# A change to a kernel

A Trainium2 kernel in Tile for eight cores. Each change is traced through the code before it is run; then its result is given, and at the end why.

## The kernel

This version passes the check below. Lines that stand in the diff are not repeated here, as marked.

~~~python
import concourse.bass as bass
import concourse.tile as tile
from concourse import mybir
BF = mybir.dt.bfloat16
F32 = mybir.dt.float32
I32 = mybir.dt.int32
ALU = mybir.AluOpType
ACTF = mybir.ActivationFunctionType
AX = mybir.AxisListType
ET = mybir.EngineType
GROUPS = [list(range(8))]
P = 128
EPS_LN = 1e-05
EPS_RMS = 1.1920929e-07
def input_shard_spec():
    return {"x": (("core_a", "core_b", "hbm"), None, None, None)}
def bc(ap, axis, n):
    shape = list(ap.shape)
    shape[axis] = n
    return ap.broadcast_to(shape)
def kernel(tc, ins, outs):
    nc = tc.nc
    out = outs[0]
    ins = {k: v.ap() if hasattr(v, "ap") else v for k, v in ins.items()}
    V, S, G, T = nc.vector, nc.scalar, nc.gpsimd, nc.tensor
    with (
        tc.sbuf_pool(name="cst", bufs=1) as cst,
        tc.sbuf_pool(name="wk", bufs=1) as wk,
        tc.psum_pool(name="ps", bufs=1) as ps,
    ):
        def sb(name, shape, dt=BF):
            return cst.tile(shape, dt, name=name)
        def bank(name, tag, dt=F32):
            return ps.tile([P, 512 if dt == F32 else 1024], dt, name=name, tag=tag)
        every = sb("every", [P, 8, 256])
# ... lines 36 to 65 stand in the diff
            G.iota(pi[:], pattern=[[0, 1]], base=0, channel_multiplier=1)
            ti = sb("ti", [P, 4], I32)
            G.iota(ti[:], pattern=[[1, 4]], base=128, channel_multiplier=-1)
            uq = sb("uq", [16, 128])
# ... lines 70 to 97 stand in the diff
            pif = sb("pif", [P, 1], F32)
            V.tensor_copy(pif[:], pi[:])
            ident = sb("ident", [P, P])
# ... lines 101 to 126 stand in the diff
                    wt = bank(f"warm{warm[0]}", tag)
                    warm[0] += 1
                    for _ in range(n):
                        T.matmul(wt[:, 0:cols], lhsT=zw[:, 0:128], rhs=zw[:, 0:cols], start=True, stop=True)
            def tr(dst, src, k):
# ... lines 132 to 139 stand in the diff
                    f0 = (c * 2 + ih) * 128
                    for t in range(2):
# ... lines 142 to 148 stand in the diff
            for ih in range(2):
                V.tensor_copy(xs2[ih][:].rearrange("p n i j -> p i n j"), xs[:, ih * 8:(ih + 1) * 8])
            for ih in range(2):
                px.append(bank(f"px{ih}", "DE"[ih], BF))
# ... lines 153 to 181 stand in the diff
            tr(pw[:, 0:16], uq[:], 16)
# ... lines 183 to 204 stand in the diff
            mm(pb[:, 32:48], flat(kr_r[:]), qrw[:])
            mm(pb[:, 48:64], av_r[:], woT)
            wb = bank("wb", "D")
            for kt in range(6):
# ... lines 209 to 308 stand in the diff
            pn = [wk.tile([P, 8, 16], BF, name=f"pn{g}") for g in range(2)]
# ... lines 310 to 317 stand in the diff
                V.tensor_tensor(pn[g][:], pe[g][:], bc(rd[g][:].unsqueeze(2), 2, 16), ALU.mult)
# ... lines 319 to 388 stand in the diff
                for j in range(4):
# ... lines 390 to 399 stand in the diff
            def combine(e):
# ... lines 401 to 418 stand in the diff
            inc = cc.remote_dma_broadcast_einops(every[:], osb[:], remote_sem=recv, repeat="R p f -> S p R f")
            cc.wait_inc(recv, inc, acquire=[every[:]])
        nc.sync.dma_start(
            out=out.rearrange("(r b) t d -> (b t) r d", r=8), in_=every[:],
        )
~~~

## The check

Each version is built for the chip and then run in the instruction-level simulator with its race detector on. The run must end, and the outputs must be finite and agree with the reference within bounds. A version can fail by a data race, a semaphore race, a deadlock, NaN or inf, wrong values, a read of memory that it has not written, or a refusal by the build. The simulator fills memory that was never written with NaN and refuses most reads of bytes that still belong to an earlier tile. Tile gives a tile its slot at its first write; tiles of one tag take their slots in the order in which the code first writes them, while other ready work may be reordered; a deadlock over slots is found when the kernel is built.

## Change 1, to the kernel above

~~~diff
--- before.py
+++ after.py
@@ -36,30 +36,27 @@
         osb = sb("osb", [P, 256])
         with tc.manual_schedule(engines={ET.PE, ET.DVE, ET.Activation, ET.Pool, ET.SP}):
             S.preload_act_table_set("natural_log_exp_and_others")
+            D = nc.sync
             tw = sb("tw", [P, 2, 768])
             xs = sb("xs", [96, 16, 4, 16])
             twv = ins["L0_tok_W"].rearrange("(t p) f -> p t f", p=P)
-            nc.sync.dma_start(out=tw[:, :, 0:256], in_=twv[:, :, 0:256])
+            D.dma_start(out=tw[:, :, 0:256], in_=twv[:, :, 0:256])
             S.dma_start(
                 out=xs[:].rearrange("p i n j -> p (i n j)"),
                 in_=ins["x"].rearrange("b c (n i) w -> (b c n) (i w)", i=16),
             )
-            nc.sync.dma_start(out=tw[:, :, 256:768], in_=twv[:, :, 256:768])
-            kr = sb("kr", [64, 16])
-            S.dma_start(out=kr[:], in_=ins["L0_attn_W_KR"])
-            qr = sb("qr", [64, 16])
-            nc.sync.dma_start(out=qr[:], in_=ins["L0_attn_W_QR"])
+            D.dma_start(out=tw[:, :, 256:768], in_=twv[:, :, 256:768])
             dkv = sb("dkv", [P, 2, 16])
             S.dma_start(out=dkv[:], in_=ins["L0_attn_W_DKV"].rearrange("(t p) d -> p t d", p=P))
-            wu = sb("wu", [P, 2, 1])
-            nc.sync.dma_start(out=wu[:], in_=ins["L0_ffn_Wu"].rearrange("(t p) o -> p t o", p=P))
-            b1r = sb("b1r", [32, 128])
-            nc.sync.dma_start(out=b1r[:], in_=ins["L0_ffn_b1"].rearrange("e (t f) -> (e t) f", f=128))
-            w1 = [sb(f"w1_{e}", [P, 2, 1024]) for e in range(4)]
-            w2 = [sb(f"w2_{e}", [P, 8, 256]) for e in range(4)]
-            for e in range(4):
-                nc.sync.dma_start(out=w1[e][:], in_=ins["L0_ffn_W1"][e].rearrange("(t p) f -> p t f", p=P))
-                nc.sync.dma_start(out=w2[e][:], in_=ins["L0_ffn_W2"][e].rearrange("(t p) d -> p t d", p=P))
+            dq = sb("dq", [P, 16])
+            D.dma_start(out=dq[:], in_=ins["L0_attn_W_DQ"])
+            posb = sb("posb", [17, 256])
+            S.dma_start(out=posb[0:16, :], in_=ins["L0_tok_pos_emb"])
+            D.dma_start(out=posb[16:17, :], in_=ins["L0_tok_b"].rearrange("(o f) -> o f", o=1))
+            kr = sb("kr", [64, 16])
+            D.dma_start(out=kr[:], in_=ins["L0_attn_W_KR"])
+            qr = sb("qr", [64, 16])
+            D.dma_start(out=qr[:], in_=ins["L0_attn_W_QR"])
             ji = sb("ji", [P, P], I32)
             G.iota(ji[:], pattern=[[1, P]], base=0, channel_multiplier=0)
             pi = sb("pi", [P, 1], I32)
@@ -70,28 +67,37 @@
             G.dma_start(out=uq[:], in_=ins["L0_attn_W_UQ"])
             ukv = sb("ukv", [32, 256])
             G.dma_start(out=ukv[:], in_=ins["L0_attn_W_UKV"])
-            dq = sb("dq", [P, 16])
-            G.dma_start(out=dq[:], in_=ins["L0_attn_W_DQ"])
-            posb = sb("posb", [17, 256])
-            G.dma_start(out=posb[0:16, :], in_=ins["L0_tok_pos_emb"])
-            G.dma_start(out=posb[16:17, :], in_=ins["L0_tok_b"].rearrange("(o f) -> o f", o=1))
-            wo = sb("wo", [16, 16])
-            G.dma_start(out=wo[:], in_=ins["L0_attn_W_O"])
             qw = sb("qw", [P, 16])
             G.dma_start(out=qw[:], in_=bc(ins["L0_attn_q_norm_w"].rearrange("(o f) -> o f", o=1), 0, P))
             kw = sb("kw", [P, 16])
             G.dma_start(out=kw[:], in_=bc(ins["L0_attn_k_norm_w"].rearrange("(o f) -> o f", o=1), 0, P))
+            wo = sb("wo", [16, 16])
+            G.dma_start(out=wo[:], in_=ins["L0_attn_W_O"])
+            w1 = [sb(f"w1_{e}", [P, 2, 1024]) for e in range(4)]
+            w2 = [sb(f"w2_{e}", [P, 8, 256]) for e in range(4)]
+            G.memset(w1[0][:, 0, 0:1], 0.0)
+            b1r = sb("b1r", [32, 128])
+            G.dma_start(out=b1r[:], in_=ins["L0_ffn_b1"].rearrange("e (t f) -> (e t) f", f=128))
+            wu = sb("wu", [P, 2, 1])
+            G.dma_start(out=wu[:], in_=ins["L0_ffn_Wu"].rearrange("(t p) o -> p t o", p=P))
             bu = sb("bu", [P, 1])
             G.dma_start(out=bu[:], in_=bc(ins["L0_ffn_bu"].rearrange("(o f) -> o f", o=1), 0, P))
             b2 = sb("b2", [4, 256])
             G.dma_start(out=b2[:], in_=ins["L0_ffn_b2"])
+            nbu = wk.tile([P, 1], F32, name="nbu")
+            G.tensor_scalar(nbu[:], bu[:], -1.0, 0.0, ALU.mult, ALU.add)
+            def load1(e):
+                D.dma_start(out=w1[e][:], in_=ins["L0_ffn_W1"][e].rearrange("(t p) f -> p t f", p=P))
+            def load2(e):
+                D.dma_start(out=w2[e][:], in_=ins["L0_ffn_W2"][e].rearrange("(t p) d -> p t d", p=P))
+            load1(0), load1(1), load2(0), load1(2), load2(1), load1(3), load2(2), load2(3)
             zw = sb("zw", [P, 512])
             V.memset(zw[:], 0.0)
             cen = sb("cen", [P, 2, 256])
             V.memset(cen[:], -1.0 / 256)
             tiny = sb("tiny", [P, P])
             V.memset(tiny[:], 16 * 2.0 ** -23 / 256)
-            ones = sb("ones", [P, P])
+            ones = sb("ones", [P, 1])
             V.memset(ones[:], 1.0 / 256)
             sel = sb("sel", [17, 8, 16])
             V.memset(sel[:], 1.0)
@@ -101,26 +107,18 @@
             V.tensor_scalar(ident[:], ji[:], pif[:], None, ALU.is_equal)
             for t in range(2):
                 V.tensor_add(cen[:, t, t * P:(t + 1) * P], cen[:, t, t * P:(t + 1) * P], ident[:])
-            V.tensor_copy(sel[0:16], bc(ident[0:16, 0:16].unsqueeze(1), 1, 8))
             pd = sb("pd", [P, 2], I32)
             V.tensor_scalar(pd[:, 0:1], pi[:], 4, None, ALU.arith_shift_right)
             V.tensor_scalar(pd[:, 1:2], pi[:], 15, None, ALU.bitwise_and)
+            jd = sb("jd", [P, P], I32)
+            V.tensor_scalar(jd[:], ji[:], 4, None, ALU.arith_shift_right)
             pdf = sb("pdf", [P, 2], F32)
             V.tensor_copy(pdf[:], pd[:])
-            jd = sb("jd", [P, P], I32)
-            V.tensor_scalar(jd[:], ji[:], 4, None, ALU.arith_shift_right)
+            V.tensor_copy(sel[0:16], bc(ident[0:16, 0:16].unsqueeze(1), 1, 8))
             bd = sb("bd", [P, P])
             V.tensor_scalar(bd[:], jd[:], pdf[:, 0:1], None, ALU.is_equal)
-            mneg = sb("mneg", [P, 16])
-            V.tensor_scalar(mneg[:], ji[:, 0:16], pdf[:, 1:2], -1e30, ALU.is_gt, ALU.mult)
-            tm = sb("tm", [P, 4], I32)
-            V.tensor_scalar(tm[:], ti[:], 3, None, ALU.bitwise_and)
-            thr4 = sb("thr4", [P, 4], F32)
-            V.tensor_scalar(thr4[:], tm[:], 0.25, None, ALU.mult)
-            inv = sb("inv", [P, 4], F32)
-            V.tensor_scalar(inv[:], tm[:], 1.0, None, ALU.add)
-            V.reciprocal(inv[:], inv[:])
             bdv = bd[:].rearrange("p (h q) -> p h q", h=8)
+            flat = lambda a: a.rearrange("p a b -> p (a b)")
             warm = [0]
             def dummy(n, cols=512, tag="G"):
                 if n:
@@ -132,8 +130,14 @@
                 T.transpose(dst, src, ident[0:k, 0:k])
             def mm(dst, l, r, start=True, stop=True):
                 T.matmul(dst, lhsT=l, rhs=r, start=start, stop=stop, skip_group_check=True)
-            dummy(7)
+            dq_r = sb("dq_r", [P, 8, 16])
+            S.copy(dq_r[:], bc(dq[:].unsqueeze(1), 1, 8))
+            dkv_r = sb("dkv_r", [P, 2, 8, 16])
+            S.copy(dkv_r[:], bc(dkv[:].unsqueeze(2), 2, 8))
+            kr_r = sb("kr_r", [64, 8, 16])
+            dummy(3)
             twT = [sb(f"twT{c}", [P, 2, 256]) for c in range(3)]
+            twTf = [flat(t[:]) for t in twT]
             def prep_w(c):
                 b = bank(f"pcw{c}", "ABC"[c])
                 for ih in range(2):
@@ -142,7 +146,7 @@
                         mm(b[:, ih * 256:(ih + 1) * 256], tw[:, t, f0:f0 + 128], cen[:, t, :], t == 0, t == 1)
                 return b
             pcw = [prep_w(0)]
-            V.tensor_copy(twT[0][:].rearrange("p a b -> p (a b)"), pcw[0][:])
+            S.copy(twTf[0], pcw[0][:])
             xs2 = [sb(f"xs2_{ih}", [96, 4, 8, 16]) for ih in range(2)]
             xT = [sb(f"xT{ih}", [P, 3, 128]) for ih in range(2)]
             px = []
@@ -153,29 +157,26 @@
                 pxv = px[ih][:, 0:384].rearrange("p (c j b n) -> p j b c n", c=3, j=4, b=8)
                 for nj in range(4):
                     tr(pxv[:, nj], xs2[ih][:, nj].rearrange("p i j -> p (i j)"), 96)
-            pxo = [px[ih][:, 0:384].rearrange("p (c j m) -> p c m j", c=3, j=4) for ih in range(2)]
-            V.tensor_copy(xT[0][:].rearrange("p c (m j) -> p c m j", j=4), pxo[0])
-            S.copy(xT[1][:].rearrange("p c (m j) -> p c m j", j=4), pxo[1])
             for c in (1, 2):
                 pcw.append(prep_w(c))
-            S.copy(twT[1][:].rearrange("p a b -> p (a b)"), pcw[1][:])
-            V.tensor_copy(twT[2][:].rearrange("p a b -> p (a b)"), pcw[2][:])
+            for ih in range(2):
+                V.tensor_copy(
+                    xT[ih][:].rearrange("p c (m j) -> p c m j", j=4),
+                    px[ih][:, 0:384].rearrange("p (c j m) -> p c m j", c=3, j=4),
+                )
+            S.copy(twTf[1], pcw[1][:])
             pst = sb("pst", [17, 6], F32)
             V.bn_stats(pst[:], posb[:])
             pmv = sb("pmv", [17, 2], F32)
             V.bn_aggr(pmv[:], pst[:])
+            qrw = sb("qrw", [64, 16])
+            V.tensor_mul(qrw[:], qr[:], qw[0:64, :])
             posc = sb("posc", [17, 256])
             V.tensor_scalar(posc[:], posb[:], pmv[:, 0:1], None, ALU.subtract)
             pmb = sb("pmb", [17, 1])
             V.tensor_copy(pmb[:], pmv[:, 0:1])
-            dq_r = sb("dq_r", [P, 8, 16])
-            G.tensor_copy(dq_r[:], bc(dq[:].unsqueeze(1), 1, 8))
-            dkv_r = sb("dkv_r", [P, 2, 8, 16])
-            G.tensor_copy(dkv_r[:], bc(dkv[:].unsqueeze(2), 2, 8))
-            kr_r = sb("kr_r", [64, 8, 16])
-            G.tensor_copy(kr_r[:], bc(kr[:].unsqueeze(1), 1, 8))
-            qrw = sb("qrw", [64, 16])
-            G.tensor_mul(qrw[:], qr[:], qw[0:64, :])
+            V.tensor_copy(twTf[2], pcw[2][:])
+            S.mul(kr_r[:], bc(kr[:].unsqueeze(1), 1, 8), 2.0 ** -9.5)
             qk4 = sb("qk4", [P, 16])
             V.scalar_tensor_tensor(qk4[:], qw[:], 4.0, kw[:], ALU.mult, ALU.mult)
             pw = bank("pw", "H", BF)
@@ -183,22 +184,18 @@
             tr(pw[:, 16:48], ukv[:, 0:128], 32)
             tr(pw[:, 48:80], ukv[:, 128:256], 32)
             tr(pw[0:16, 80:96], wo[:], 16)
-            tr(pw[:, 96:128], b1r[:], 32)
             wT = sb("wT", [P, 96])
             S.copy(wT[:, 0:80], pw[:, 0:80])
             S.copy(wT[0:16, 80:96], pw[0:16, 80:96])
-            b1T = sb("b1T", [P, 32], F32)
-            S.copy(b1T[:], pw[:, 96:128])
             uqT = wT[:, 0:16]
             ukvT = wT[:, 16:80].rearrange("p (t m) -> p t m", t=2)
             woT = wT[0:16, 80:96]
-            flat = lambda a: a.rearrange("p a b -> p (a b)")
             pa = bank("pa", "H")
             for t in range(2):
                 mm(pa[0:16, 0:128], ukvT[:, t, 16:32], flat(dkv_r[:, t]), t == 0, t == 1)
             av_r = sb("av_r", [16, 128])
-            S.copy(av_r[:], pa[0:16, 0:128])
-            pb = bank("pb", "F")
+            S.mul(av_r[:], pa[0:16, 0:128], 2.0 ** -9.5)
+            pb = bank("pb", "E")
             mm(pb[:, 0:16], flat(dq_r[:]), uqT)
             for t in range(2):
                 mm(pb[:, 16:32], flat(dkv_r[:, t]), ukvT[:, t, 0:16], t == 0, t == 1)
@@ -209,100 +206,119 @@
                 for t in range(2):
                     mm(wb[:, kt:kt + 1], tw[:, t, kt * 128:(kt + 1) * 128], ones[:, 0:1], t == 0, t == 1)
             pr = sb("pr", [P, 5, 16])
-            S.copy(flat(pr[:, 0:4]), pb[:, 0:64])
-            G.tensor_mul(pr[:, 4], pr[:, 1], qk4[:])
-            wbs = sb("wbs", [P, 6])
-            S.copy(wbs[:], wb[:, 0:6])
+            V.tensor_copy(flat(pr[:, 0:4]), pb[:, 0:64])
+            V.tensor_mul(pr[:, 4], pb[:, 16:32], qk4[:])
             abd = sb("abd", [P, 5, 8, 16])
             V.tensor_tensor(
                 abd[:], bc(pr[:].unsqueeze(2), 2, 8), bc(bdv.unsqueeze(1), 1, 5), ALU.mult
             )
             A = [flat(abd[:, i]) for i in range(5)]
-            hcT = [wk.tile([P, P], BF, name=f"hcT{g}") for g in range(2)]
+            wbs = sb("wbs", [P, 6])
+            S.copy(wbs[:], wb[:, 0:6])
+            hcT = wk.tile([P, 2, P], BF, name="hcT")
             selv = flat(sel[:])
             for g in range(2):
                 b = bank(f"hc{g}", "FG"[g])
-                mm(b[:, 0:128], posc[:, g * P:(g + 1) * P], selv, True, False)
                 for c in range(3):
                     for ih in range(2):
-                        mm(b[:, 0:128], twT[c][:, ih, g * P:(g + 1) * P], xT[ih][:, c], False, c == 2 and ih == 1)
+                        mm(b[:, 0:128], twT[c][:, ih, g * P:(g + 1) * P], xT[ih][:, c], c == 0 and ih == 0, False)
+                mm(b[:, 0:128], posc[:, g * P:(g + 1) * P], selv, False, True)
                 if g == 0:
-                    V.tensor_copy(hcT[0][:], b[:, 0:128])
+                    V.tensor_copy(hcT[:, 0], b[:, 0:128])
                 else:
-                    S.copy(hcT[1][:], b[:, 0:128])
+                    S.copy(hcT[:, 1], b[:, 0:128])
             sqh = wk.tile([P, 2, P], BF, name="sqh")
-            pqk, sq, ss, lns, rs = [], [], [], [], []
+            pqk, sq, ss, rs = [], [], [], []
             for g in range(2):
                 b = bank(f"pqk{g}", "AB"[g])
-                mm(b[:, 0:128], A[0], hcT[g][:])
-                mm(b[:, 128:256], A[1], hcT[g][:])
+                for i, a in enumerate((0, 1, 4)):
+                    mm(b[:, i * 128:(i + 1) * 128], A[a], hcT[:, g], i == 0, i == 2)
                 pqk.append(b)
-                V.tensor_mul(sqh[:, g], hcT[g][:], hcT[g][:])
-                s = wk.tile([P, 256], BF, name=f"sq{g}")
-                S.activation(s[:], b[:, 0:256], ACTF.Square)
-                sq.append(s)
-            for g in range(2):
+                V.tensor_mul(sqh[:, g], hcT[:, g], hcT[:, g])
+                sq.append(wk.tile([P, 256], BF, name=f"sq{g}"))
+            for g in range(2):
+                S.activation(sq[g][:], pqk[g][:, 0:256], ACTF.Square)
+            pH = [bank(f"pH{g}", "HG"[g]) for g in range(2)]
+            def embed(g):
+                d = pH[g][:, 0:128]
+                mm(d, selv, posc[:, g * P:(g + 1) * P], True, False)
+                for c in range(3):
+                    for ih in range(2):
+                        mm(d, xT[ih][:, c], twT[c][:, ih, g * P:(g + 1) * P], False, False)
+            def fill(n, cols=128):
+                for _ in range(n):
+                    mm(pH[0][:, 512 - cols:512], zw[:, 0:128], zw[:, 0:cols], False, False)
+            def norms(g):
                 b = bank(f"ss{g}", "CD"[g])
+                n = 3 - g
                 for gg in range(2):
-                    mm(b[:, 0:256].rearrange("p (a t) -> p a t", a=2), tiny[:], bc(sqh[:, gg].unsqueeze(1), 1, 2), gg == 0, False)
-                if g == 0:
-                    mm(b[:, 256:384], ones[:], sqh[:, 0], False, False)
-                    mm(b[:, 256:384], ones[:], sqh[:, 1], False, True)
+                    mm(
+                        b[:, 0:n * 128].rearrange("p (a t) -> p a t", a=n), tiny[:],
+                        bc(sqh[:, gg].unsqueeze(1), 1, n), gg == 0, False,
+                    )
                 mm(b[:, 0:256], bd[:], sq[g][:], False, True)
                 ss.append(b)
-            pH = bank("pH", "H")
-            mm(pH[:, 0:256], selv, posc[:], True, False)
-            mm(pH[:, 256:257], selv, pmb[:], False, False)
-            for c in range(3):
-                for ih in range(2):
-                    mm(pH[:, 0:256], xT[ih][:, c], twT[c][:, ih], False, False)
-                    mm(pH[:, 256:257], xT[ih][:, c], wbs[:, c * 2 + ih:c * 2 + ih + 1], False, False)
-            rr = wk.tile([P, P], BF, name="rr")
-            lr = wk.tile([P, P], F32, name="lr")
-            for g in range(2):
-                l = wk.tile([P, 256], F32, name=f"lns{g}")
-                r = wk.tile([P, 256], BF, name=f"rs{g}")
-                S.activation(l[:], ss[g][:, 0:256], ACTF.Ln, bias=16 * EPS_RMS * EPS_LN)
+            embed(0)
+            norms(0)
+            norms(1)
+            embed(1)
+            for g in range(2):
+                n = (3 - g) * 128
+                l = wk.tile([P, n], F32, name=f"lns{g}")
+                r = wk.tile([P, n], BF, name=f"rs{g}")
+                S.activation(l[:], ss[g][:, 0:n], ACTF.Ln, bias=16 * EPS_RMS * EPS_LN)
                 S.activation(r[:], l[:], ACTF.Exp, scale=-0.5)
                 rs.append(r)
-                if g == 0:
-                    S.activation(lr[:], ss[0][:, 256:384], ACTF.Ln, bias=EPS_LN)
-                    S.activation(rr[:], lr[:], ACTF.Exp, scale=-0.5)
-            pkv, kt, vv = [], [], []
+            rr = rs[0][:, 256:384]
+            mneg = sb("mneg", [P, 16])
+            V.tensor_scalar(mneg[:], ji[:, 0:16], pdf[:, 1:2], -1e30, ALU.is_gt, ALU.mult)
+            nident = sb("nident", [P, P])
+            V.tensor_scalar(nident[:], ident[:], -1.0, None, ALU.mult)
+            qk = [wk.tile([P, 2, P], BF, name=f"qk{g}") for g in range(2)]
             qe = [wk.tile([P, 8, 8, 16], BF, name=f"qe{g}") for g in range(2)]
-            pS = []
-            for g in range(2):
-                qh = wk.tile([P, 128], BF, name=f"qh{g}")
-                V.tensor_mul(qh[:], pqk[g][:, 0:128], rs[g][:, 0:128])
-                zk = wk.tile([P, 128], BF, name=f"zk{g}")
-                V.tensor_mul(zk[:], hcT[g][:], rs[g][:, 128:256])
-                zr = wk.tile([P, 128], BF, name=f"zr{g}")
-                V.tensor_mul(zr[:], hcT[g][:], rr[:])
+            zr = wk.tile([P, 2, P], BF, name="zr")
+            kt = [wk.tile([P, P], BF, name=f"kt{g}") for g in range(2)]
+            vv = [wk.tile([P, 8, 16], BF, name=f"vv{g}") for g in range(2)]
+            k1 = wk.tile([P, P], BF, name="k1")
+            def scale_qk(g):
+                V.tensor_mul(
+                    qk[g][:], pqk[g][:, 0:384].rearrange("p (a t) -> p a t", a=3)[:, 0:3:2],
+                    rs[g][:, 0:256].rearrange("p (a t) -> p a t", a=2),
+                )
+            def expand_q(g):
                 V.tensor_tensor(
-                    qe[g][:], bc(qh[:].rearrange("p (b q) -> p b q", b=8).unsqueeze(2), 2, 8),
+                    qe[g][:], bc(qk[g][:, 0].rearrange("p (b q) -> p b q", b=8).unsqueeze(2), 2, 8),
                     bc(bdv.unsqueeze(1), 1, 8), ALU.mult,
                 )
+            V.tensor_mul(zr[:], hcT[:], bc(rr.unsqueeze(1), 1, 2))
+            scale_qk(0)
+            expand_q(0)
+            scale_qk(1)
+            pkv = []
+            for g in range(2):
                 b = bank(f"pkv{g}", "EF"[g])
-                mm(b[:, 0:128], A[4], zk[:], True, False)
-                mm(b[:, 0:128], A[2], zr[:], False, True)
-                mm(b[:, 128:256], zr[:], A[3], False, True)
-                k = wk.tile([P, 128], BF, name=f"kt{g}")
-                S.copy(k[:], b[:, 0:128])
-                v = wk.tile([P, 8, 16], BF, name=f"vv{g}")
-                S.copy(flat(v[:]), b[:, 128:256])
-                kt.append(k)
-                vv.append(v)
-                sc = bank(f"pS{g}", "AB"[g])
+                mm(b[:, 0:128], A[2], zr[:, g], True, False)
+                mm(b[:, 128:256], zr[:, g], A[3], False, True)
+                S.copy(kt[g][:], b[:, 0:128])
+                pkv.append(b)
+            V.tensor_add(k1[:], qk[1][:, 1], kt[1][:])
+            expand_q(1)
+            for g in range(2):
+                S.copy(flat(vv[g][:]), pkv[g][:, 128:256])
+            pS = [bank(f"pS{g}", "AB"[g]) for g in range(2)]
+            for g in range(2):
                 mm(
-                    sc[:, 0:128].rearrange("p (b k) -> p b k", b=8), ident[:],
+                    pS[g][:, 0:128].rearrange("p (b k) -> p b k", b=8), ident[:],
                     bc(mneg[:].unsqueeze(1), 1, 8), True, False,
                 )
                 for bi in range(8):
-                    mm(sc[:, bi * 16:(bi + 1) * 16], flat(qe[g][:, bi]), k[:, bi * 16:(bi + 1) * 16], False, bi == 7)
-                pS.append(sc)
-            pn, pP, pte = [], [], []
-            mx = [wk.tile([P, 8], F32, name=f"mx{g}") for g in range(2)]
-            sd = [wk.tile([P, 8, 16], F32, name=f"sd{g}") for g in range(2)]
+                    c = slice(bi * 16, (bi + 1) * 16)
+                    if g == 0:
+                        mm(pS[g][:, c], flat(qe[g][:, bi]), kt[0][:, c], False, False)
+                        mm(pS[g][:, c], flat(qe[g][:, bi]), qk[0][:, 1, c], False, False)
+                    else:
+                        mm(pS[g][:, c], flat(qe[g][:, bi]), k1[:, c], False, False)
+            mx = [wk.tile([P, 8], BF, name=f"mx{g}") for g in range(2)]
             pe = [wk.tile([P, 8, 16], BF, name=f"pe{g}") for g in range(2)]
             sm = [wk.tile([P, 8], F32, name=f"sm{g}") for g in range(2)]
             rd = [wk.tile([P, 8], F32, name=f"rd{g}") for g in range(2)]
@@ -310,8 +326,9 @@
             sv = [pS[g][:, 0:128].rearrange("p (b k) -> p b k", b=8) for g in range(2)]
             for g in range(2):
                 V.tensor_reduce(mx[g][:], sv[g], AX.X, ALU.max)
-                V.tensor_tensor(sd[g][:], sv[g], bc(mx[g][:].unsqueeze(2), 2, 16), ALU.subtract)
-                S.activation(flat(pe[g][:]), flat(sd[g][:]), ACTF.Exp)
+                mm(sv[g], nident[:], bc(mx[g][:].unsqueeze(2), 2, 16), False, True)
+                S.activation(flat(pe[g][:]), pS[g][:, 0:128], ACTF.Exp)
+            pP = []
             for g in range(2):
                 V.tensor_reduce(sm[g][:], pe[g][:], AX.X, ALU.add)
                 V.reciprocal(rd[g][:], sm[g][:])
@@ -319,70 +336,94 @@
                 pt = bank(f"pP{g}", "CD"[g], BF)
                 tr(pt[:, 0:128], flat(pn[g][:]), P)
                 pP.append(pt)
-            for g in range(2):
-                pt = wk.tile([P, 8, 8, 16], BF, name=f"pte{g}")
+            st = wk.tile([P, 2, 6], F32, name="st")
+            xb = wk.tile([P, 2, P], BF, name="xb")
+            ptes = [wk.tile([P, 8, 8, 16], BF, name=f"pte{g}") for g in range(2)]
+            for g in range(2):
                 V.tensor_tensor(
-                    pt[:], bc(pP[g][:, 0:128].rearrange("p (h q) -> p h q", h=8).unsqueeze(2), 2, 8),
+                    ptes[g][:], bc(pP[g][:, 0:128].rearrange("p (h q) -> p h q", h=8).unsqueeze(2), 2, 8),
                     bc(bdv.unsqueeze(1), 1, 8), ALU.mult,
                 )
                 for h in range(8):
-                    c0 = g * 128 + h * 16
-                    mm(pH[:, c0:c0 + 16], flat(pt[:, h]), vv[g][:, h], False, g == 1 and h == 7)
-            st = wk.tile([P, 6], F32, name="st")
-            V.bn_stats(st[:], pH[:, 0:256])
+                    mm(pH[g][:, h * 16:(h + 1) * 16], flat(ptes[g][:, h]), vv[g][:, h], False, False)
+            S.copy(xb[:, 0], pH[0][:, 0:128])
+            for g in range(2):
+                V.bn_stats(st[:, g], pH[g][:, 0:128])
+            S.copy(xb[:, 1], pH[1][:, 0:128])
             mv = wk.tile([P, 2], F32, name="mv")
             V.bn_aggr(mv[:], st[:])
             l2 = wk.tile([P, 1], F32, name="l2")
             S.activation(l2[:], mv[:, 1:2], ACTF.Ln, bias=EPS_LN)
             r2 = wk.tile([P, 1], F32, name="r2")
             S.activation(r2[:], l2[:], ACTF.Exp, scale=-0.5)
-            xn = wk.tile([P, 256], BF, name="xn")
-            V.tensor_scalar(xn[:], pH[:, 0:256], mv[:, 0:1], r2[:], ALU.subtract, ALU.mult)
+            none = sb("none", [P, P])
+            V.memset(none[:], -1.0)
+            dr = wk.tile([P, 2, P], BF, name="dr")
+            V.tensor_scalar(dr[:, 0], ident[:], r2[:], None, ALU.mult)
+            V.tensor_scalar(dr[:, 1], ident[:], r2[:], mv[:, 0:1], ALU.mult, ALU.mult)
+            for g in range(2):
+                for c in range(3):
+                    for ih in range(2):
+                        k = c * 2 + ih
+                        mm(pH[g][:, 0:128], xT[ih][:, c], bc(wbs[:, k:k + 1], 1, 128), False, False)
+                mm(pH[g][:, 0:128], selv, bc(pmb[:], 1, 128), False, False)
             yT = []
             for g in range(2):
-                b = bank(f"pT{g}", "CD"[g], BF)
-                tr(b[:, 0:128], xn[:, g * P:(g + 1) * P], P)
+                b = bank(f"pT{g}", "EF"[g])
+                mm(b[:, 0:128], xb[:, g], dr[:, 0], True, False)
+                mm(b[:, 0:128], none[:], dr[:, 1], False, True)
                 y = wk.tile([P, P], BF, name=f"yT{g}")
                 (V.tensor_copy if g == 0 else S.copy)(y[:], b[:, 0:128])
                 yT.append(y)
-            mh = wk.tile([P, 1], F32, name="mh")
-            V.tensor_copy(mh[:], pH[:, 256:257])
-            acc = wk.tile([P, 256], F32, name="acc")
-            nbu = wk.tile([P, 1], F32, name="nbu")
-            G.tensor_scalar(nbu[:], bu[:], -1.0, 0.0, ALU.mult, ALU.add)
-            pu = bank("pu", "F")
+            pw2 = bank("pw2", "A", BF)
+            tr(pw2[:, 0:32], b1r[:], 32)
+            b1T = sb("b1T", [P, 32], F32)
+            V.tensor_copy(b1T[:], pw2[:, 0:32])
+            tm = sb("tm", [P, 4], I32)
+            V.tensor_scalar(tm[:], ti[:], 3, None, ALU.bitwise_and)
+            thr4 = sb("thr4", [P, 4], F32)
+            V.tensor_scalar(thr4[:], tm[:], 0.25, None, ALU.mult)
+            inv = sb("inv", [P, 4], F32)
+            V.tensor_scalar(inv[:], tm[:], 1.0, None, ALU.add)
+            V.reciprocal(inv[:], inv[:])
             eu = wk.tile([P, 1], F32, name="eu")
             u = wk.tile([P, 1], F32, name="u")
+            uinv = wk.tile([P, 4], F32, name="uinv")
             cf = wk.tile([P, 4], F32, name="cf")
             cfb = wk.tile([P, 4], BF, name="cfb")
             cT = wk.tile([4, 128], BF, name="cT")
-            def gate_a():
+            pu = pH[0][:, 200:201]
+            pc = pH[0][0:4, 256:384]
+            def gate_logit():
                 for g in range(2):
-                    mm(pu[:, 0:1], yT[g][:], wu[:, g, :], g == 0, g == 1)
-                S.activation(eu[:], pu[:, 0:1], ACTF.Exp, bias=nbu[:], scale=-1.0)
-                V.tensor_scalar(u[:], eu[:], 1.0, None, ALU.add)
-                V.reciprocal(u[:], u[:])
-                V.tensor_scalar(cf[:], thr4[:], u[:], u[:], ALU.is_lt, ALU.mult)
-                V.tensor_mul(cf[:], cf[:], inv[:])
-                V.tensor_copy(cfb[:], cf[:])
-            def gate_b():
-                pc = bank("pc", "F", BF)
-                tr(pc[0:4, 0:128], cfb[:], P)
-                S.copy(cT[:], pc[0:4, 0:128])
-            def gate_c():
-                pz = bank("pz", "F")
-                mm(pz[:, 0:256], cT[:], b2[:])
-                V.tensor_add(acc[:], acc[:], pz[:, 0:256])
+                    mm(pu, yT[g][:], wu[:, g, :], False, False)
+                S.activation(eu[:], pu, ACTF.Exp, bias=nbu[:], scale=-1.0)
+            def gate_weights(step):
+                if step == 0:
+                    V.tensor_scalar(u[:], eu[:], 1.0, None, ALU.add)
+                elif step == 1:
+                    V.reciprocal(u[:], u[:])
+                elif step == 2:
+                    V.tensor_scalar(uinv[:], inv[:], u[:], None, ALU.mult)
+                elif step == 3:
+                    V.scalar_tensor_tensor(cf[:], thr4[:], u[:], uinv[:], ALU.is_lt, ALU.mult)
+                    G.tensor_copy(cfb[:], cf[:])
+            def gate_bias():
+                mm(pc, cfb[:], ident[:], False, False)
+                S.copy(cT[:], pc)
+            def gate_bias2():
+                for g in range(2):
+                    mm(pH[g][:, 0:128], cT[:], b2[:, g * P:(g + 1) * P], False, True)
+            acc = wk.tile([P, 256], F32, name="acc")
             hT = [wk.tile([P, 8, 128], BF, name=f"hT{e}") for e in range(4)]
-            py = [bank(f"py{e}", "GH"[e % 2]) for e in range(2)]
-            ftags = "ABCDE"
+            py = [bank(f"py{e}", "EF"[e % 2]) for e in range(2)]
+            ftags = "BCDA"
             cnt = [0]
-            def ffn1(e, half):
-                fb = bank(f"fb{e}{half}", ftags[cnt[0] % 5])
+            def ffn1(e, half, hook=None):
+                fb = bank(f"fb{e}{half}", ftags[cnt[0] % 4])
                 cnt[0] += 1
                 for j in range(4):
                     f = half * 4 + j
-                    t = e * 8 + f
                     slot = fb[:, j * 128:(j + 1) * 128]
                     for g in range(2):
                         mm(slot, w1[e][:, g, f * 128:(f + 1) * 128], yT[g][:], g == 0, g == 1)
@@ -390,10 +431,12 @@
                     f = half * 4 + j
                     t = e * 8 + f
                     slot = fb[:, j * 128:(j + 1) * 128]
-                    if j % 2 == 1:
+                    if half:
                         S.activation(hT[e][:, f, :], slot, ACTF.Relu, bias=b1T[:, t:t + 1])
                     else:
                         V.tensor_scalar(hT[e][:, f, :], slot, b1T[:, t:t + 1], 0.0, ALU.add, ALU.max)
+                        if hook is not None:
+                            hook(j)
             def ffn2(e, half):
                 for f in range(half * 4, half * 4 + 4):
                     mm(py[e % 2][:, 0:256], hT[e][:, f, :], w2[e][:, f, :], f == 0, f == 7)
@@ -401,18 +444,20 @@
                 dst = osb if e == 3 else acc
                 V.scalar_tensor_tensor(dst[:], py[e % 2][:, 0:256], cf[:, e:e + 1], acc[:], ALU.mult, ALU.add)
             ffn1(0, 0)
-            S.activation(acc[:], pH[:, 0:256], ACTF.Identity, bias=mh[:])
             ffn1(0, 1)
-            gate_a()
-            ffn1(1, 0)
-            gate_b()
+            gate_logit()
+            ffn1(1, 0, gate_weights)
             ffn1(1, 1)
-            gate_c()
+            gate_bias()
             for e in range(4):
                 for half in range(2):
                     ffn2(e, half)
                     if e < 2:
                         ffn1(e + 2, half)
+                    if e == 0 and half == 0:
+                        gate_bias2()
+                        for g in range(2):
+                            S.copy(acc[:, g * P:(g + 1) * P], pH[g][:, 0:128])
                 combine(e)
         with tc.collective(replica_groups=GROUPS, shared_outs=[every[:]], sems=1) as cc:
             (recv,) = cc.sems
~~~

### Trace

1. The hunks in order.
- Loads: `D = nc.sync`. `dq`, `posb`, `kr` and `qr` move between queues; `b1r` and `wu` go to `G`. A `G.memset(w1[0][:, 0, 0:1], 0.0)` precedes `load1(0)`. `nbu` moves up and `ones` shrinks to [P,1].
- Constants: `jd`, `sel`, `flat` reordered; `mneg`, `tm`, `thr4`, `inv` moved later. `dq_r` and `dkv_r` go to `S`.
- Weights: `twTf` copies move; `kr_r` and `av_r` gain 2.0 ** -9.5; `pb` moves from tag F to E; the `b1r` transpose moves to `pw2` (tag A).
- Embedding and QK: one `hcT` [P,2,P]; `pqk` gets three column blocks; `pH` becomes two banks, H and G; `norms` uses three or two blocks.
- Attention: `k1`, the `mx` subtraction by `nident`, output into `pH[g]`.
- Tail: LN by `dr`, gate inside `pH[0]`, `py` on E/F, FFN tags BCDA.

2. Are the moved loads in place before their readers? `dq` is written by `D` before `S.copy(dq_r...)`, `posb` by two DMAs on disjoint rows before `bn_stats`, and `kr` before `S.mul(kr_r...)`. `b1r` is loaded on `G` long before `tr(pw2[:, 0:32], b1r[:], 32)`. The new memset and `load1(0)` write the same bytes, so the load waits for the memset and then overwrites it. The Trainium skill's DMA page ties casting to GpSimd; weights already went over `nc.sync` into BF tiles, and `dq`/`posb` come from the same input set. The dtypes are not printed, but nothing printed distinguishes these two.

3. Can a tag deadlock under a fixed engine order? This needs a later tile of a tag first written before the earlier tile's last access in program order.
- A: `pcw0` (read by `S.copy(twTf[0]...)`), `pqk0` (last read `scale_qk(0)`), `pS0` (last read Exp), `pw2` (read into `b1T`), then `fb11`, `fb31`.
- B: `pcw1`, `pqk1` (last read `scale_qk(1)`, before `pS`), `pS1`, `fb00`, `fb20`.
- C: `pcw2`, `ss0`, `pP0`, `fb01`, `fb21`. D: `px0`, `wb`, `ss1`, `pP1`, `fb10`, `fb30`; `wbs` is copied before `norms(1)`.
- E: `px1`, `pb`, `pkv0`, `pT0`, `py0`. The `xT` copies precede `pb`; `pr[:, 4]` is the last read of `pb`; `vv` copies precede `pT0`.
- F: `hc0`, `pkv1`, `pT1`, `py1`. G: warm bank, `hc1`, `pH1`; `hc1` is copied before `embed(1)`. H: `pw`, `pa`, `pH0`; `av_r` is read before `embed(0)`.
Each last access comes first, so every slot is released in program order.

4. Do the written-bits give the right sums in `pqk` and `ss`? `i == 0` starts the bank; blocks 1 and 2 find clear bits and overwrite. In `norms(0)`, n = 3: the gg=0 matmul starts columns 0:384, gg=1 adds, then `bd` adds on 0:256 only. For g=1, n = 2 covers 0:256. Columns 256:384 of `ss0` hold only the scaled variance.

5. Is `rr` still an inverse deviation? `tiny` is 16·2^-23/256, so block 256:384 with its bias is 2^-19(var+eps), and exp(-0.5 ln) gives 2^9.5 times the old value. `zr` meets only `A[2]` and `A[3]`. These come from `kr_r` and `av_r`, each multiplied by 2^-9.5. The factors cancel.

6. Is scaling after `A[4]` equal to scaling before? `abd` is block diagonal over heads of 16 rows and `rs` is constant within a head because `bd` sums heads. `[:, 0:3:2]` picks blocks 0 and 2, matched with `rs` blocks 0 (q) and 1 (k). The product commutes. For g=0 two matmuls add `kt[0]` and `qk[0][:, 1]`; for g=1 `k1` holds their sum.

7. Softmax: `nident` times broadcast `mx` adds -mx[q,b] to `pS` in every k column, after the reduction has read the bank. `mx` is rounded to BF, but softmax is unchanged by a shift common to a row, and the diagonal keeps it finite. The reduction is a max, not a sum, so nothing accumulates in low precision; `sm` stays F32.

8. `pH` in sequence. `embed(g)` starts each bank once on columns 0:128. Attention adds eight 16-column blocks, h=0 at 0:16, h=3 at 48:64, h=7 at 112:128. `xb` and `bn_stats` read that centred value; then the means from `wbs` and `pmb` are added, each after those reads by the write-after-read dependency. Could the missing stop flag matter at the read? The Trainium skill's PSUM page says `last_mm` has no observable effect and permits a synchronised read in mid-group; `skip_group_check=True` covers the group check.

9. `st` is [P,2,6], two equal 128-element halves, aggregated to `mv`. `yT` receives xb^T·diag(r2) minus r2·mean through `none`: out[f,t] = xb[t,f]·r2[t] − r2[t]·mean[t]. This equals the old normalised transpose, with bfloat16 rounding on `r2`.

10. Do `pu` and `pc` start on stale data? They lie at `pH[0]` column 200 and columns 256:384. `embed(0)`'s start cleared the whole bank's bits, and no called line writes these columns in between; `fill` is never called. Thus g=0 overwrites `pu`, g=1 adds, and `pc` overwrites.

11. Gate hooks: `ffn1(1, 0, gate_weights)` takes the vector branch, so j = 0, 1, 2, 3 runs all four steps: 1+eu, reciprocal, `uinv`, then `cf` and `cfb`. `b1T` is written before `ffn1(0, 0)`. `G.tensor_copy` touches SBUF only. `cT` precedes `gate_bias2`.

12. Tail loop: at e=0, half=0, `gate_bias2` adds the bias to `pH`, `acc` copies both halves, and `combine(0)` reads `acc` later. `py[0]` is reused at e=2 after `combine(0)`; e=3 writes `osb`. The collective lines are unchanged.

13. Legality: `pr[:, 4]`, `scale_qk` and the `ptes` product each take one PSUM input. Pointer scalars are F32. FFN blocks use 4·128 = 512 columns, one bank. `flat` is now defined before `twTf`, and `ones[:, 0:1]` fits the new shape.

14. No fault was met on any schedule. The riskiest new access is the gate's `pu`/`pc` inside `pH[0]` without a start; it is closed by the starting matmul `mm(d, selv, posc[:, g * P:(g + 1) * P], True, False)`. The remaining doubt is rounding and builder checks. The forecast is a pass.

Verdict before the run: it passes the check (chance of passing: 84 in 100).

### Result

The version passed the check.

## Why change 1 passed

A near version was refused by the build:

~~~text
AssertionError: tensor_tensor: in0 and in1 cannot both be in PSUM; an instruction reads at most one non-scalar input from PSUM (copy one to SBUF first)
~~~

From that version to this one:

~~~diff
--- before.py
+++ after.py
@@ -237,6 +237,6 @@
                 V.tensor_mul(sqh[:, g], hcT[:, g], hcT[:, g])
                 sq.append(wk.tile([P, 256], BF, name=f"sq{g}"))
-            S.activation(sq[0][:], pqk[0][:, 0:256], ACTF.Square)
-            V.tensor_mul(sq[1][:], pqk[1][:, 0:256], pqk[1][:, 0:256])
+            for g in range(2):
+                S.activation(sq[g][:], pqk[g][:, 0:256], ACTF.Square)
             pH = [bank(f"pH{g}", "HG"[g]) for g in range(2)]
             def embed(g):
@@ -381,7 +381,7 @@
             V.tensor_copy(b1T[:], pw2[:, 0:32])
             tm = sb("tm", [P, 4], I32)
-            G.tensor_scalar(tm[:], ti[:], 3, None, ALU.bitwise_and)
+            V.tensor_scalar(tm[:], ti[:], 3, None, ALU.bitwise_and)
             thr4 = sb("thr4", [P, 4], F32)
-            G.tensor_scalar(thr4[:], tm[:], 0.25, None, ALU.mult)
+            V.tensor_scalar(thr4[:], tm[:], 0.25, None, ALU.mult)
             inv = sb("inv", [P, 4], F32)
             V.tensor_scalar(inv[:], tm[:], 1.0, None, ALU.add)
@@ -442,11 +442,4 @@
                     mm(py[e % 2][:, 0:256], hT[e][:, f, :], w2[e][:, f, :], f == 0, f == 7)
             def combine(e):
-                if e == 0:
-                    for g in range(2):
-                        c = slice(g * P, (g + 1) * P)
-                        V.scalar_tensor_tensor(
-                            acc[:, c], py[0][:, c], cf[:, 0:1], pH[g][:, 0:128], ALU.mult, ALU.add
-                        )
-                    return
                 dst = osb if e == 3 else acc
                 V.scalar_tensor_tensor(dst[:], py[e % 2][:, 0:256], cf[:, e:e + 1], acc[:], ALU.mult, ALU.add)
@@ -464,4 +457,6 @@
                     if e == 0 and half == 0:
                         gate_bias2()
+                        for g in range(2):
+                            S.copy(acc[:, g * P:(g + 1) * P], pH[g][:, 0:128])
                 combine(e)
         with tc.collective(replica_groups=GROUPS, shared_outs=[every[:]], sems=1) as cc:
~~~

The deciding rule comes from the message: one instruction reads at most one non-scalar input from PSUM. The Trainium skill's PSUM page gives the same limit for VectorE. It adds that a second PSUM input would read as zeros with no error on the chip; that the builder refuses it is shown by the message.

The squares of `pqk` are where the near version first broke it. This version writes `S.activation(sq[g][:], pqk[g][:, 0:256], ACTF.Square)` for both g: one PSUM input, squared by the function. The near version computed g = 1 as `V.tensor_mul(sq[1][:], pqk[1][:, 0:256], pqk[1][:, 0:256])`, where both inputs are the same PSUM bank. The message names no line, but its `tensor_tensor` with in0 and in1 fits this product, the only two-tensor product in the near version with both inputs in PSUM.

The near version's `combine` for e = 0 broke the same rule: `py[0][:, c]` and `pH[g][:, 0:128]` are both PSUM tensors in one `V.scalar_tensor_tensor`. Whether the builder would also refuse that was not run. Here `S.copy(acc[:, g * P:(g + 1) * P], pH[g][:, 0:128])` first moves the `pH` half to SBUF, so `combine` reads only `py` from PSUM. `cf[:, e:e + 1]` is a scalar in SBUF.

The trace in hindsight. The forecast was right. One detail of step 1 is false: `qr` does not move between queues, since it was loaded by `nc.sync` and `D` is `nc.sync`; only its place in that queue changes, and the verdict does not rest on it. Step 13 came nearest the deciding rule: "each take one PSUM input" holds for `pr[:, 4]`, `scale_qk` and the `ptes` product. It did not list the `Square` activations or `combine`, where the near version broke the rule; step 12 covers the order of the `acc` copies. Step 2 rested on a guess about input dtypes. The simulator pass settles that doubt for the builder, as well as the bfloat16 rounding and the mid-group reads of `pH` for the check's bounds; the chip was not run.

To carry over. When a change moves an elementwise product or a combine onto VectorE, list the memory of both tensor inputs, including a tensor multiplied by itself; two PSUM inputs are refused for `tensor_tensor`.
